# A change to a kernel

A Trainium2 kernel in Tile. Each change is traced through the code before it is run; then its result is given, and at the end why.

## The inputs

The reference program's inputs, by name, type and shape:

~~~text
L0_attn_x: float32 [8, 512, 128]
L0_attn_time_maa_x: float32 [1, 1, 128]
L0_attn_time_maa: float32 [4, 1, 1, 128]
L0_attn_time_maa_w1: float32 [128, 128]
L0_attn_time_maa_w2: float32 [4, 128, 32]
L0_attn_time_decay: float32 [1, 1, 128]
L0_attn_time_decay_w1: float32 [64, 128]
L0_attn_time_decay_w2: float32 [128, 64]
L0_attn_time_aaaaa: float32 [1, 1, 128]
L0_attn_time_aaa_w1: float32 [16, 128]
L0_attn_time_aaa_w2: float32 [128, 16]
L0_attn_time_kkk_w1: float32 [16, 128]
L0_attn_time_kkk_w2: float32 [128, 16]
L0_attn_gate_w1: float32 [128, 128]
L0_attn_gate_w2: float32 [128, 128]
L0_attn_time_misc_a: float32 [1, 1, 128]
L0_attn_ma_w1: float32 [16, 128]
L0_attn_ma_w2: float32 [128, 16]
L0_attn_time_misc_k: float32 [1, 1, 128]
L0_attn_mk_w1: float32 [16, 128]
L0_attn_mk_w2: float32 [128, 16]
L0_attn_receptance: float32 [128, 128]
L0_attn_key_w: float32 [128, 128]
L0_attn_value: float32 [128, 128]
L0_attn_output: float32 [128, 128]
L0_attn_ln_w: float32 [128]
L0_attn_ln_b: float32 [128]
L0_attn_time_faaaa: float32 [128]
L0_ffn_Wr: float32 [48, 128]
L0_ffn_W1: float32 [48, 4, 128, 128]
L0_ffn_b1: float32 [48, 4, 128]
L0_ffn_W2: float32 [48, 4, 128, 32]
L0_ffn_b2: float32 [48, 4, 32]
L1_attn_Wq: float32 [256, 128]
L1_attn_Wk: float32 [256, 128]
L1_attn_Wv: float32 [128, 128]
L1_attn_Wo: float32 [128, 128]
L1_ffn_Wg: float32 [128, 8]
L1_ffn_W1: float32 [8, 128, 512]
L1_ffn_b1: float32 [8, 512]
L1_ffn_W2: float32 [8, 512, 128]
L1_ffn_b2: float32 [8, 128]
L2_attn_qkv_w: float32 [128, 384]
L2_attn_qkv_b: float32 [384]
L2_attn_out_w: float32 [128, 128]
L2_attn_out_b: float32 [128]
L2_attn_g_attn: float32 [128]
L2_attn_b_attn: float32 [128]
L2_attn_g1: float32 [128]
L2_attn_b1: float32 [128]
L2_attn_g2: float32 [128]
L2_attn_b2: float32 [128]
L2_attn_w_ctx: float32 [128, 128]
L2_attn_w_x: float32 [128, 128]
L2_attn_b_inl: float32 [128]
L2_attn_ff_w1: float32 [128, 512]
L2_attn_ff_b1: float32 [512]
L2_attn_ff_w2: float32 [512, 128]
L2_attn_ff_b2: float32 [128]
L2_ffn_w1_w: float32 [512, 128]
L2_ffn_w1_s: float32 [512]
L2_ffn_w2_w: float32 [512, 128]
L2_ffn_w2_s: float32 [512]
L2_ffn_h1_w: float32 [512, 512]
L2_ffn_h1_s: float32 [512]
L2_ffn_h2_w: float32 [512, 512]
L2_ffn_h2_s: float32 [512]
L2_ffn_w3_w: float32 [128, 512]
L2_ffn_w3_s: float32 [128]
L3_attn_W_in: float32 [128, 812]
L3_attn_W_out: float32 [256, 128]
L3_attn_dt_bias: float32 [4]
L3_attn_B_bias: float32 [4, 128]
L3_attn_C_bias: float32 [4, 128]
L3_attn_B_norm_w: float32 [128]
L3_attn_C_norm_w: float32 [128]
L3_attn_D: float32 [4]
L3_ffn_Wq: float32 [128, 128]
L3_ffn_Wk: float32 [128, 128]
L3_ffn_Wv: float32 [128, 128]
L3_ffn_Wo: float32 [128, 128]
L3_ffn_Wff: float32 [128, 128]
~~~

## The kernel

This version passes the check below. Parts that the changes do not touch are left out, as marked.

~~~python
# ... lines 1 to 4 stand in the diff
from concourse import mybir
from concourse.masks import make_identity
F32 = mybir.dt.float32
BF16 = mybir.dt.bfloat16
I32 = mybir.dt.int32
U32 = mybir.dt.uint32
AF = mybir.ActivationFunctionType
ALU = mybir.AluOpType
AX = mybir.AxisListType
PSUM = bass.MemoryType.PSUM
DRAM = bass.MemoryType.DRAM
P = 128
B = 8
T = 512
C = 128
N = B * T
NT = N // P
JT = T // P
H = 16
LAG = 2
E0, CAP0 = 48, 128
E1, CAP1 = 8, 1024
FF1 = 512
NEG = -1.0e30
class Pack:
    def __init__(self):
        self.parts, self.at, self.n = [], {}, 0
    def add(self, name, a, row=0):
        assert a.ndim == 2 and row + a.shape[0] <= P
        self.parts.append((a, row, self.n))
        self.at[name] = (row, a.shape[0], self.n, a.shape[1])
        self.n += a.shape[1]
    def array(self):
        out = np.zeros((P, self.n), np.float32)
        for a, row, col in self.parts:
            out[row : row + a.shape[0], col : col + a.shape[1]] = a
        return out
class Consts:
    def __init__(self, tile_, at):
        self.t, self.at = tile_, at
    def __getitem__(self, name):
        row, rows, col, cols = self.at[name]
        return self.t[row : row + rows, col : col + cols]
def rows(v):
    return np.tile(np.asarray(v).reshape(1, -1), (P, 1))
def col(v):
    return np.asarray(v).reshape(-1, 1)
def bc(ap, axis, n):
    a = ap.unsqueeze(axis)
    shape = list(a.shape)
    shape[axis] = n
    return a.to_broadcast(shape)
class Kern:
    def __init__(self, ctx, tc):
        self.ctx, self.tc, self.nc = ctx, tc, tc.nc
        nc = self.nc
        self.pers = ctx.enter_context(tc.tile_pool(name="pers", bufs=1))
        self.ps = None
        self.dram = ctx.enter_context(tc.tile_pool(name="dram", bufs=1, space=DRAM))
        self.ident = self.pers.tile([P, P], F32, name="ident")
        make_identity(nc, self.ident)
        self.ones = self.pers.tile([P, P], F32, name="ones")
        nc.gpsimd.memset(self.ones, 1.0)
        self.n_evac = 0
    @contextmanager
    def banks(self, name, **bufs):
        with self.tc.tile_pool(name=name, bufs=1, space=PSUM) as pool:
            old, self.ps = self.ps, (pool, bufs)
            yield
            self.ps = old
    def psum(self, tag, shape):
        pool, bufs = self.ps
        return pool.tile(list(shape), F32, tag=tag, name=tag, bufs=bufs[tag])
    def pa(self, shape=(P, 512)):
        return self.psum("pa", shape)
    def pf(self, shape=(P, 512)):
        return self.psum("pf", shape)
    def pu(self, n):
        return self.psum("pu", (P, n, 512))
    def evac(self, out, in_):
        self.n_evac += 1
        if self.n_evac % 2:
            self.nc.scalar.copy(out, in_)
        else:
            self.nc.vector.tensor_copy(out, in_)
    def load_consts(self, pool, ap, at, name):
        t = pool.tile([P, ap.shape[1]], F32, name=name)
        self.nc.sync.dma_start(t, ap)
        return Consts(t, at)
# ... lines 94 to 97 left out
    def layernorm(self, pool, x, xn, eps, nt=NT, group=8):
        nc = self.nc
        s1 = pool.tile([P, nt], F32, name="ln_s1")
        ss = pool.tile([P, nt], F32, name="ln_ss")
        for g in range(0, nt, group):
# ... lines 103 to 106 left out
            sq = pool.tile([P, group, C], F32, name="ln_sq")
# ... lines 108 to 110 left out
        nc.scalar.activation(std, ss, AF.Sqrt, bias=eps, scale=1.0 / C)
# ... lines 112 to 115 left out
    def to_features(self, src, dst, nt=NT, scale=None, bias=None):
        nc = self.nc
        for g in range(0, nt, 4):
            ps = self.psum("pa" if "pa" in self.ps[1] else "pf", (P, 4, P))
            for i in range(4):
                nc.tensor.transpose(ps[:, i, :], src[:, g + i, :], self.ident)
            out = dst[:, g * P : (g + 4) * P]
            flat = ps.rearrange("p a b -> p (a b)")
            if scale is not None:
                nc.vector.tensor_scalar(out, flat, scale, bias, ALU.mult, ALU.add)
            else:
                self.evac(out, flat)
    def combine(self, pool, x, s, f_dram=None, f=None, x_dram=None):
        nc = self.nc
        G = 8
# ... lines 131 to 145 left out
    def causal(self, a, n=None, src=None):
        pattern = [[1, P]] if n is None else [[0, n], [1, P]]
        self.nc.gpsimd.affine_select(
            a, a if src is None else src, pattern, ALU.is_ge, 0.0, base=0, channel_multiplier=-1
        )
    def score(self, kT, qT, g, i0, n_heads, c0, m, q0, pu, stop=True):
        for i in range(n_heads):
            r = slice((i0 + i) * 32, (i0 + i) * 32 + 32)
            self.nc.tensor.matmul(
                pu[:, i, 0:m], kT[r, g, c0 : c0 + P], qT[r, g, q0 : q0 + m], start=True, stop=stop
            )
    def weigh(self, po, va, at_, i0, n_heads, q0, first, last):
        m = T - q0
        for i in range(n_heads):
            o = slice((i0 + i) * 32, (i0 + i) * 32 + 32)
            self.nc.tensor.matmul(
                po[o, q0:], va[:, i, :], at_[:, i, 0:m], start=first, stop=last
            )
    def normalize(self, pool, out, po, count=None, more=None):
        nc = self.nc
        oT = pool.tile([P, T], F32, name="oT_n")
        self.evac(oT, po)
        ps = self.pf((P, JT, P))
        for qt in range(JT):
# ... lines 170 to 172 left out
        den = pool.tile([P, JT, 4], F32, name="den")
# ... lines 174 to 183 left out
    def padded_values(self, pool, name, ones):
        bufs = [pool.tile([P, JT, H, 32], F32, name=f"{name}{i}") for i in range(2)]
        for t in bufs:
            self.nc.gpsimd.memset(t, 0.0)
            if ones:
                self.nc.gpsimd.memset(t[:, :, :, 8:9], 1.0)
        return bufs
    def project(self, pool, src, w, out, bias=None):
        nc = self.nc
        sT = pool.tile([P, JT * P], F32, name="proj_t")
        self.to_features(src, sT, nt=JT)
        ps = self.pf((P, JT, C))
        for i in range(JT):
            if bias is not None:
                nc.tensor.matmul(ps[:, i, :], self.ones[0:1, :], bias, start=True, stop=False)
            nc.tensor.matmul(ps[:, i, :], sT[:, i * P : (i + 1) * P], w, start=bias is None, stop=True)
        self.evac(out, ps)
        return sT
    def zero_dram(self, pool, d):
        z = pool.tile([P, 8, C], F32, name="zeros")
# ... lines 204 to 220 left out
    one = np.zeros((P, 1), np.float32)
    one[96] = 1.0
    p.add("wa_one", one)
    w2 = np.zeros((P, 3 * C), np.float32)
# ... lines 225 to 227 left out
    w2[96] = np.concatenate([g("time_decay").ravel(), g("time_aaaaa").ravel(), g("time_misc_a").ravel()])
# ... lines 229 to 233 left out
    one = np.zeros((64, 1), np.float32)
    one[48] = 1.0
    p.add("k_one", one)
    w2 = np.zeros((64, 2 * C), np.float32)
# ... lines 238 to 255 left out
def layer0(k, x, A, at):
# ... lines 257 to 260 left out
    with ExitStack() as ctx:
        ctx.enter_context(k.banks("l0p", pa=5, pf=3))
        pool = lambda name, bufs=1, **kw: ctx.enter_context(tc.tile_pool(name=name, bufs=bufs, **kw))
        cp = pool("l0c")
        cn = k.load_consts(cp, A["c0"], at, "c0")
        xT = cp.tile([P, B, T + 1], F32, name="xT0")
# ... lines 267 to 275 left out
        fp = pool("l0f", 1)
# ... lines 277 to 279 left out
        own = cp.tile([P, 4, C], F32, name="own0")
        for i, n in enumerate(("receptance", "key_w", "key_w", "value")):
            nc.gpsimd.tensor_copy(own[:, i, :], cn[n])
        def front(jt):
            G = fp.tile([P, B, C], F32, name="Gt", bufs=2)
            F = {n: fp.tile([P, B, C], F32, name=n) for n in ("Rt", "EWt", "Kt", "Vt", "KNt", "Bt")}
# ... lines 286 to 369 left out
        with tc.tile_pool(name="l0a", bufs=2) as tp, tc.tile_pool(name="l0a1", bufs=1) as tp1:
# ... lines 371 to 427 left out
        ep = pool("l0e", 2)
        bp = pool("l0b", 1)
        up = pool("l0u", 2)
# ... lines 431 to 493 left out
        for jt in range(JT):
            G, KE, S = ready
# ... lines 496 to 546 left out
                oT = bp.tile([P, 4, P], F32, name="oT")
# ... lines 548 to 555 left out
    with tc.tile_pool(name="l0z", bufs=2) as zp:
        k.combine(zp, x, x, f_dram=f_d, x_dram=x_tok)
def heads32(w, n):
    out = np.zeros((w.shape[0], 4, 4, 32), np.float32)
    out[:, :, :, :n] = w.reshape(w.shape[0], 4, 4, n)
    return out.reshape(w.shape[0], 4 * P)
# ... lines 562 to 578 left out
def choose1(k, cn, xT, idx, gate):
    nc, tc = k.nc, k.tc
    M = E1 * NT
    with tc.tile_pool(name="ch", bufs=1) as pool, tc.tile_pool(name="ch2", bufs=2) as pool2:
        tl = lambda name, shape, dt=F32: pool.tile([P, *shape], dt, name=name)
        ps = k.pf((P, NT, E1))
# ... lines 585 to 622 left out
        ps = k.pf()
# ... lines 624 to 654 left out
        ps = k.pf((P, E1, 2, 8))
# ... lines 656 to 665 left out
def layer1(k, x, A, at):
# ... lines 667 to 669 left out
    with ExitStack() as ctx:
        ctx.enter_context(k.banks("l1p", pu=3, pf=2))
        pool = lambda name, bufs=1, **kw: ctx.enter_context(tc.tile_pool(name=name, bufs=bufs, **kw))
        cp = pool("l1c")
        cn = k.load_consts(cp, A["c1"], at, "c1")
        xT = cp.tile([P, N], F32, name="xT1")
        s = cp.tile([P, NT, C], F32, name="s1")
        idx = cp.tile([P, E1, 8], I32, name="idx1")
        gate = cp.tile([P, E1, 8], F32, name="gate1")
        va2 = k.padded_values(cp, "va1", True)
        with tc.tile_pool(name="l1a", bufs=2) as tp, tc.tile_pool(name="l1a1", bufs=1) as tp1:
# ... lines 681 to 690 left out
        wp, ep, qp, sp, yp = (
            work.enter_context(tc.tile_pool(name="l1" + n, bufs=bufs))
            for n, bufs in (("w", 2), ("e", 2), ("q", 2), ("s", LAG + 2), ("y", 2))
        )
        def experts():
            for e in range(E1):
# ... lines 697 to 727 left out
                po = k.pu(2)
# ... lines 729 to 746 left out
        qk, vals = {}, {}
        def project_qk(b, g):
            if g == 0:
                qk[b] = qp.tile([P, 4, T], F32, name="qT"), qp.tile([P, 4, T], F32, name="kT")
            ps = k.pu(2)
            for i, w in enumerate(("Wq", "Wk")):
                nc.tensor.matmul(
                    ps[:, i, :], cn[w][:, g * P : (g + 1) * P], xT[:, b * T : (b + 1) * T], start=True, stop=True
                )
            nc.scalar.copy(qk[b][0][:, g, :], ps[:, 0, :])
            nc.vector.tensor_copy(qk[b][1][:, g, :], ps[:, 1, :])
        def values(b):
            va = va2[b % 2]
# ... lines 760 to 762 left out
            for j in range(JT):
                t0 = (b * JT + j) * P
                nc.tensor.matmul(pv[:, j, :], xT[:, t0 : t0 + P], cn["Wv"], start=True, stop=True)
# ... lines 766 to 768 left out
            for qt in range(JT):
                for kc in range(qt + 1):
                    nc.tensor.matmul(
                        ph[:, qt, :], k.half_causal if kc == qt else k.half, V[:, kc, :],
                        start=(kc == 0), stop=(kc == qt),
                    )
            nc.vector.tensor_copy(hb, ph)
            yb = yp.tile([P, JT, C], F32, name="yb1")
            vals[b] = va, hb, yb
        units = [(b, g, kc) for b in range(B) for g in range(4) for kc in range(JT)]
        held, po = {}, {}
        def sums(u):
            b, g, kc = units[u]
            va, hb, yb = vals[b]
            if kc == 0:
                po[0] = k.pf()
            k.weigh(po[0], va[:, kc, g * 4 : g * 4 + 4], held.pop(u), 0, 4, kc * P, kc == 0, kc == JT - 1)
            if kc < JT - 1:
                return
            gs = slice(g * 32, g * 32 + 32)
            k.normalize(yp, yb[:, :, gs], po[0], k.half_count, hb[:, :, gs])
            if g == 3:
                k.project(yp, yb, cn["Wo"], s[:, b * JT : (b + 1) * JT, :])
        side = experts()
        values(0)
        for g in range(4):
            project_qk(0, g)
        for u, (b, g, kc) in enumerate(units):
            qT, kT = qk[b]
            m = T - kc * P
            at_ = held[u] = sp.tile([P, 4, T], F32, name="at1")
            pairs = [(i, k.pu(2)) for i in (0, 2)]
            for i, pu in pairs:
                k.score(kT, qT, g, i, 2, kc * P, m, kc * P, pu)
            for i, pu in pairs:
                nc.scalar.activation(
                    at_[:, i : i + 2, 0:m], pu[:, :, 0:m], AF.Square, bias=k.rsqrt2, scale=32.0**-0.5
                )
            k.causal(at_[:, :, 0:P], 4)
            if u >= LAG:
                sums(u - LAG)
            if u % 2:
                next(side, None)
            if b + 1 < B and kc == 2:
                project_qk(b + 1, g)
            if b + 1 < B and (g, kc) == (3, 0):
                values(b + 1)
        for u in range(len(units) - LAG, len(units)):
            sums(u)
        for _ in side:
            pass
        work.close()
        zp = pool("l1z", 2)
# ... lines 822 to 849 stand in the diff
    q = Pack()
    for n in ("w1", "w2"):
        q.add(n, f(n + "_w").T)
    for n in ("h1", "h2", "w3"):
        m = f(n + "_w").T
        q.add(n, m.reshape(4, P, m.shape[1]).transpose(1, 0, 2).reshape(P, -1))
    for n in ("w1_s", "w2_s", "h1_s", "h2_s"):
# ... lines 857 to 1085 stand in the diff
ROUND = 1.5 * 2.0**23
NPAR = 44
def pack3(i):
    g = lambda n: np.asarray(i["L3_attn_" + n])
    w = g("W_in")
    p = Pack()
    p.add("zx", w[:, 0:512])
    p.add("bcp", w[:, 512:812])
    p.add("trap", w[:, 776:780])
    p.add("WbT", w[:, 512:640].T)
    p.add("WcT", w[:, 640:768].T)
    p.add("W_out", g("W_out").reshape(2, P, C).transpose(1, 0, 2).reshape(P, 2 * C))
    p.add("dt_bias", rows(g("dt_bias")))
    p.add("D", rows(g("D")))
    p.add("nw", rows(np.concatenate([g("B_norm_w"), g("C_norm_w")])))
    p.add("nwT", np.stack([g("B_norm_w"), g("C_norm_w")], 1))
    p.add("kq", rows(np.concatenate([g("B_bias").ravel(), g("C_bias").ravel()])))
    p.add("kqT", np.concatenate([g("B_bias").reshape(HM, C), g("C_bias").reshape(HM, C)]).T)
    f = lambda n: np.asarray(i["L3_ffn_" + n])
    q = Pack()
    for n in ("Wq", "Wk", "Wv", "Wff"):
        q.add(n, f(n))
    mask = np.zeros((P, 4), np.float32)
    wo = np.zeros((4, 4, 32, C), np.float32)
    for v in range(4):
        for s in range(4):
            mask[s * 32 + v * 8 : s * 32 + v * 8 + 8, v] = 1.0
            wo[v, s, 0:8] = f("Wo")[(4 * s + v) * 8 : (4 * s + v) * 8 + 8]
    q.add("own", mask)
    q.add("Wo", wo.reshape(4, P, C).transpose(1, 0, 2).reshape(P, 4 * C))
    return (p.at, q.at), {"c3": p.array(), "f3": q.array()}
def softplus(nc, pool, x):
    shape = list(x.shape)
    tl = lambda name: pool.tile(shape, F32, name=name)
    e, z, q, p = tl("sp_e"), tl("sp_z"), tl("sp_q"), tl("sp_p")
    nc.scalar.activation(e, x, AF.Abs)
    nc.scalar.activation(e, e, AF.Exp, scale=-1.0)
    nc.vector.tensor_scalar(z, e, 2.0, None, ALU.add)
    nc.vector.reciprocal(z, z)
# ... lines 1125 to 1132 left out
class Layer3:
    def __init__(self, k, ctx, x, A, at, out):
# ... lines 1135 to 1137 left out
        cp = self.pool("c")
        self.cn = k.load_consts(cp, A["c3"], at[0], "c3")
        self.fn = k.load_consts(cp, A["f3"], at[1], "f3")
        cn = self.cn
# ... lines 1142 to 1145 left out
        ps = k.pa()
# ... lines 1147 to 1154 left out
        self.own = cp.tile([P, 4], F32, name="own3")
        nc.vector.tensor_scalar(self.own, self.fn["own"], float(C) ** -0.5, None, ALU.mult)
        self.va2 = [cp.tile([P, JT, C + 24], F32, name=f"va3{i}") for i in range(2)]
        for t in self.va2:
            nc.gpsimd.memset(t, 0.0)
        self.sp2 = self.pool("p", 2)
        self.tp = self.pool("t", 2)
        self.ap = self.pool("a", 1)
        self.mp = self.pool("m", 2)
        self.ep = self.pool("e", LAG + 2)
        self.q = {}
    def layernorm(self, x, xn):
        k, nc = self.k, self.k.nc
        s1 = self.sp2.tile([P, JT], F32, name="s1")
        nc.vector.tensor_reduce(s1, x, AX.X, ALU.add)
        nc.vector.tensor_scalar(s1, s1, 1.0 / C, None, ALU.mult)
        nc.vector.tensor_tensor(xn, x, bc(s1, 2, C), ALU.subtract)
        r = self.rms(xn, JT, 1e-5)
        nc.vector.tensor_tensor(xn, xn, bc(r, 2, C), ALU.mult)
    def rms(self, x, n, eps, floor=False):
        nc = self.k.nc
        sq = self.tp.tile([P, n, C], F32, name="sq", bufs=1)
        nc.scalar.activation(sq, x, AF.Square)
        ss = self.sp2.tile([P, n], F32, name="ss")
        nc.vector.tensor_reduce(ss, sq, AX.X, ALU.add)
        if floor:
            nc.vector.tensor_scalar(ss, ss, eps * eps, None, ALU.max)
        else:
            nc.vector.tensor_scalar(ss, ss, 1.0 / C, eps, ALU.mult, ALU.add)
        r = self.sp2.tile([P, n], F32, name="rs")
        nc.gpsimd.tensor_tensor(r, ss, self.k.minus_half.to_broadcast([P, n]), ALU.pow)
        return r
    def begin(self, b):
        k, nc, cn, fn, tp = self.k, self.k.nc, self.cn, self.fn, self.tp
        bt = slice(b * JT, (b + 1) * JT)
        xn = tp.tile([P, JT, C], F32, name="xn3", bufs=1)
        self.layernorm(self.x[:, bt, :], xn)
        yield
        xT = tp.tile([P, T + 1], F32, name="xT3")
        nc.gpsimd.memset(xT[:, T:], 0.0)
        k.to_features(xn, xT, nt=JT)
        yield
        q = self.q[b] = {"xT": xT}
        q["qT"] = tp.tile([P, 4, T], F32, name="qT3")
        q["kT"] = tp.tile([P, T], F32, name="kT3")
        q["V"] = tp.tile([P, JT, C], F32, name="V3")
        ps = k.pa()
        nc.tensor.matmul(ps, fn["Wk"], xT[:, 0:T], start=True, stop=True)
        nc.scalar.copy(q["kT"], ps)
        ps = k.pa()
        nc.tensor.matmul(ps, fn["Wq"], xT[:, 0:T], start=True, stop=True)
        for v in range(4):
            if v % 2:
                nc.vector.tensor_scalar(q["qT"][:, v, :], ps, self.own[:, v : v + 1], None, ALU.mult)
# ... lines 1209 to 1211 left out
        ps = k.pa((P, JT, C))
        for jt in range(JT):
            nc.tensor.matmul(ps[:, jt, :], xT[:, jt * P : (jt + 1) * P], fn["Wv"], start=True, stop=True)
        k.evac(q["V"], ps)
        q["oT"] = tp.tile([P, 4, T], F32, name="oT3", bufs=1)
# ... lines 1217 to 1220 left out
        k, nc, cn, tp, ap = self.k, self.k.nc, self.cn, self.tp, self.ap
        xT = q["xT"]
# ... lines 1223 to 1242 left out
        sp = sm("sp3", 2, JT, HM)
# ... lines 1244 to 1249 left out
        src = ad.rearrange("p j h n -> p j (h n)")
# ... lines 1251 to 1257 left out
        ps = k.pa((P, 3, JT * HM))
# ... lines 1259 to 1284 left out
        W = JT * HM * NA
        ps = k.pa((P, JT, HM * NA))
        nc.tensor.matmul(ps, k.upto, src, start=True, stop=False)
# ... lines 1288 to 1302 left out
        of = lambda a: a.rearrange("p j h n -> p (j h n)")
        nc.scalar.activation(of(sin), t, AF.Sin)
        nc.scalar.activation(n, t, AF.Sin, scale=0.5)
# ... lines 1306 to 1310 left out
        k, nc, cn, mp, q = self.k, self.k.nc, self.cn, self.mp, self.q[b]
        v, xT = q["v"], q["xT"]
        tl = lambda name, *shape: mp.tile([P, *shape], F32, name=name)
        ps = k.pa()
# ... lines 1315 to 1321 left out
        bias = cn["kq"].rearrange("p (a h n) -> p a h n", a=2, h=HM)
# ... lines 1323 to 1331 left out
        ps = k.pa((P, HM, P))
# ... lines 1333 to 1355 left out
        ps = k.pa((P, HM, P))
# ... lines 1357 to 1372 left out
        py = k.pa((P, 2, HM, HP))
# ... lines 1374 to 1385 left out
        ps = k.pa((P, 2, P))
# ... lines 1387 to 1392 left out
        g, kc = divmod(u, JT)
        va = self.va2[b % 2]
        E, sm = q["held"].pop(u)
        heads = lambda a: a.rearrange("p (i v d) -> p i v d", v=4, d=8)[:, :, g, :]
# ... lines 1397 to 1400 left out
        po = q["po"][g]
# ... lines 1402 to 1410 left out
        g, kc = divmod(u, JT)
# ... lines 1412 to 1418 left out
        for n, pu in enumerate(pus):
            r = slice((i0 + n) * 32, (i0 + n) * 32 + 32)
            nc.tensor.matmul(pu, q["kT"][r, kc * P : (kc + 1) * P], q["qT"][r, g, :], start=True, stop=True)
        for n, pu in enumerate(pus):
# ... lines 1423 to 1426 left out
        k, nc, cn, fn, tp, q = self.k, self.k.nc, self.cn, self.fn, self.tp, self.q.pop(b)
        s = tp.tile([P, JT, C], F32, name="s3", bufs=1)
        ps = k.pa((P, JT, C))
# ... lines 1430 to 1438 left out
        ps = k.pa((P, JT, C))
        for qt in range(JT):
# ... lines 1441 to 1452 left out
        k.to_features(z, zT, nt=JT)
        yield
        f = tp.tile([P, JT, C], F32, name="f3", bufs=1)
        ps = k.pa((P, JT, C))
# ... lines 1457 to 1462 left out
        th = tp.tile([P, JT, C], F32, name="th3", bufs=1)
        nc.scalar.activation(th, f, AF.Tanh, scale=0.5)
        nc.vector.scalar_tensor_tensor(th, th, 1.0, f, ALU.add, ALU.mult)
        nc.vector.scalar_tensor_tensor(th, th, 0.25, s, ALU.mult, ALU.mult)
        bt = slice(b * JT, (b + 1) * JT)
# ... lines 1468 to 1470 left out
def layer3(k, x, A, at):
    with ExitStack() as ctx:
        ctx.enter_context(k.banks("l3p", pu=5, pf=1, pa=2))
        L = Layer3(k, ctx, x, A, at, k.out)
        ctx.enter_context(k.tc.manual_schedule(engines={mybir.EngineType.PE}))
        for _ in L.begin(0):
            pass
        U = 4 * JT
        HEAD = 4
# ... lines 1480 to 1513 left out
    k.eps5 = k.eps_tile(1e-5, "eps5")
    k.eps_gn = k.eps_tile(0.00064, "eps_gn")
    k.rsqrt2 = k.eps_tile(0.5**0.5, "rsqrt2")
    k.minus_half = k.eps_tile(-0.5, "minus_half")
# ... lines 1518 to 1580 left out
~~~

## The check

Each version is built for the chip and then run in the instruction-level simulator with its race detector on. The run must end, and the outputs must be finite and agree with the reference within bounds. A version can fail by a data race, a semaphore race, a deadlock, NaN or inf, wrong values, a read of memory that it has not written, or a refusal by the build. The simulator fills memory that was never written with NaN and refuses most reads of bytes that still belong to an earlier tile. Tile gives a tile its slot at its first write; tiles of one tag take their slots in the order in which the code first writes them, while other ready work may be reordered; a deadlock over slots is found when the kernel is built.

## Change 1, to the kernel above

~~~diff
--- before.py
+++ after.py
@@ -1,4 +1,5 @@
 from contextlib import ExitStack, contextmanager
+from itertools import chain
 import numpy as np
 import concourse.bass as bass
 import concourse.tile as tile
@@ -822,28 +823,35 @@
         k.combine(zp, x, s, f_dram=f_d)
 FF2 = 512
 ITERS = 8
-def bias32(v, n, fill=0.0):
-    out = np.zeros((4, 32, 4), np.float32)
-    out[:, :n, :] = v.reshape(4, 4, n).transpose(1, 2, 0)
-    out[:, n, :] = fill
-    return out.reshape(P, 4)
+def strips2(w):
+    out = np.zeros((w.shape[0], 2, 4, 32), np.float32)
+    out[:, :, :, :16] = w.reshape(w.shape[0], 2, 4, 16)
+    return out.reshape(w.shape[0], 2 * P)
 def pack2(i):
     g = lambda n: np.asarray(i["L2_attn_" + n])
     w, b = g("qkv_w"), g("qkv_b")
     p = Pack()
-    p.add("Wq", heads32(w[:, 0:C], 8))
-    p.add("Wk", heads32(w[:, C : 2 * C], 8))
+    p.add("Wq", strips2(w[:, 0:C]))
+    p.add("Wk", strips2(w[:, C : 2 * C]))
     p.add("Wv", w[:, 2 * C :])
-    p.add("bq", bias32(b[0:C], 8))
-    p.add("bk", bias32(b[C : 2 * C], 8, -1.0))
+    one = np.zeros((4, 32, 2), np.float32)
+    for v in range(2):
+        one[:, v * 8 : v * 8 + 8, v] = 1.0
+    one = one.reshape(P, 2)
+    p.add("own", one)
+    bq, bk = (strips2(b[None, n * C : (n + 1) * C]).reshape(2, P).T for n in range(2))
+    p.add("bq", np.stack([np.where(one[:, v] > 0, bq[:, t], 0.0) for t in range(2) for v in range(2)], 1))
+    bk = bk.copy()
+    bk[16::32] = -1.0
+    p.add("bk", bk)
     p.add("bv", rows(b[2 * C :]))
     for n in ("out_w", "w_ctx", "w_x", "ff_w1"):
         p.add(n, g(n))
-    p.add("out_b", g("out_b").reshape(1, C))
+    p.add("out_b", rows(g("out_b")))
     p.add("out_bc", col(g("out_b")))
     p.add("ff_w2", g("ff_w2").reshape(4, P, C).transpose(1, 0, 2).reshape(P, 4 * C))
     p.add("ff_b1", g("ff_b1").reshape(4, P).T)
-    p.add("ff_b2", g("ff_b2").reshape(1, C))
+    p.add("ff_b2", rows(g("ff_b2")))
     for n in ("g_attn", "b_attn", "g1", "b1", "g2", "b2", "b_inl"):
         p.add(n, col(g(n)))
     f = lambda n: np.asarray(i["L2_ffn_" + n])
@@ -857,229 +865,314 @@
         q.add(n, f(n).reshape(4, P).T)
     q.add("w3_s", rows(f("w3_s")))
     return (p.at, q.at), {"c2": p.array(), "f2": q.array()}
-def ffn2(k, A, at, xn, f):
-    nc, tc = k.nc, k.tc
-    with ExitStack() as ctx:
-        fp = ctx.enter_context(tc.tile_pool(name="l2f", bufs=1))
-        cn = k.load_consts(fp, A["f2"], at, "f2")
-        tp = ctx.enter_context(tc.tile_pool(name="l2t", bufs=2))
-        def hidden(src, w, scale, dst):
+class BySequence:
+    def layernorm(self, x, xn):
+        nc = self.k.nc
+        s1 = self.sp2.tile([P, JT], F32, name="s1")
+        nc.vector.tensor_reduce(s1, x, AX.X, ALU.add)
+        nc.vector.tensor_scalar(s1, s1, 1.0 / C, None, ALU.mult)
+        nc.vector.tensor_tensor(xn, x, bc(s1, 2, C), ALU.subtract)
+        r, v = self.rms(xn, JT, 1e-5)
+        nc.vector.tensor_tensor(xn, xn, bc(r, 2, C), ALU.mult)
+        return r, v
+    def power(self, v):
+        r = self.sp2.tile(list(v.shape), F32, name="rs")
+        self.k.nc.gpsimd.tensor_tensor(r, v, self.k.minus_half.to_broadcast(list(v.shape)), ALU.pow)
+        return r
+    def rms(self, x, n, eps, floor=False):
+        nc = self.k.nc
+        sq = self.tp.tile([P, n, C], F32, name="sq", bufs=1)
+        nc.scalar.activation(sq, x, AF.Square)
+        ss = self.sp2.tile([P, n], F32, name="ss")
+        nc.vector.tensor_reduce(ss, sq, AX.X, ALU.add)
+        if floor:
+            nc.vector.tensor_scalar(ss, ss, eps * eps, None, ALU.max)
+        else:
+            nc.vector.tensor_scalar(ss, ss, 1.0 / C, eps, ALU.mult, ALU.add)
+        return self.power(ss), ss
+class Layer2(BySequence):
+    def __init__(self, k, ctx, x, A, at):
+        self.k, self.x = k, x
+        nc, tc = k.nc, k.tc
+        pool = lambda name, bufs=1: ctx.enter_context(tc.tile_pool(name="l2" + name, bufs=bufs))
+        cp = pool("c")
+        self.cn = cn = k.load_consts(cp, A["c2"], at[0], "c2")
+        self.fn = fn = k.load_consts(cp, A["f2"], at[1], "f2")
+        self.half_s = cp.tile([P, 4], F32, name="half_s")
+        nc.vector.tensor_scalar(self.half_s, fn["w1_s"], 0.5, None, ALU.mult)
+        self.both_s = cp.tile([P, 4], F32, name="both_s")
+        nc.vector.tensor_tensor(self.both_s, self.half_s, fn["w2_s"], ALU.mult)
+        self.out_bc = cp.tile([P, 1], F32, name="out_bc")
+        nc.vector.tensor_scalar(self.out_bc, cn["out_bc"], 100.0, None, ALU.mult)
+        self.g1 = cp.tile([P, 2], F32, name="g1_2")
+        nc.vector.tensor_scalar(self.g1[:, 0:1], cn["g1"], 100.0, None, ALU.mult)
+        nc.vector.tensor_scalar(self.g1[:, 1:2], cn["b1"], 100.0, None, ALU.mult)
+        self.va2 = [cp.tile([P, JT, H * 9 + 23], F32, name=f"va2{i}") for i in range(2)]
+        for t in self.va2:
+            nc.gpsimd.memset(t, 0.0)
+            nc.gpsimd.memset(self.by_head(t)[:, :, :, 8:9], 1.0)
+        self.mpad = [cp.tile([P, JT, P], F32, name=f"mpad{i}") for i in range(2)]
+        for t in self.mpad:
+            nc.gpsimd.memset(t, 0.0)
+        self.sp2 = pool("p", 2)
+        self.tp = pool("t", 2)
+        self.ep = pool("e", LAG + 2)
+        self.q = {}
+    @staticmethod
+    def by_head(va):
+        return va[:, :, 0 : H * 9].rearrange("p j (h d) -> p j h d", d=9)
+    def begin(self, b):
+        k, nc, cn, tp = self.k, self.k.nc, self.cn, self.tp
+        q = self.q[b] = {}
+        bt = slice(b * JT, (b + 1) * JT)
+        xn = q["xn"] = tp.tile([P, JT, C], F32, name="xn2", bufs=3)
+        r, v = self.layernorm(self.x[:, bt, :], xn)
+        w = self.sp2.tile([P, JT], F32, name="w2")
+        nc.vector.tensor_scalar(w, v, -1e-5, None, ALU.add)
+        nc.vector.tensor_tensor(w, w, r, ALU.mult)
+        nc.vector.tensor_tensor(w, w, r, ALU.mult)
+        nc.vector.tensor_scalar(w, w, 1e-5, None, ALU.add)
+        r = self.power(w)
+        h = tp.tile([P, JT, C], F32, name="h2", bufs=1)
+        nc.vector.tensor_tensor(h, xn, bc(r, 2, C), ALU.mult)
+        yield
+        q["xT"] = tp.tile([P, T], F32, name="xT2", bufs=1)
+        k.to_features(xn, q["xT"], nt=JT)
+        yield
+        xa = tp.tile([P, T], F32, name="xa2", bufs=1)
+        k.to_features(h, xa, nt=JT, scale=cn["g_attn"], bias=cn["b_attn"])
+        nc.gpsimd.tensor_tensor(xn, xn, bc(cn["out_b"], 1, JT), ALU.add)
+        yield
+        q["qT"] = tp.tile([P, 4, T], F32, name="qT2")
+        q["kT"] = tp.tile([P, 2, T], F32, name="kT2")
+        for t in range(2):
+            ts = slice(t * P, (t + 1) * P)
+            ps = k.pa()
+            nc.tensor.matmul(ps, cn["Wk"][:, ts], xa, start=True, stop=True)
+            nc.scalar.activation(q["kT"][:, t, :], ps, AF.Identity, bias=cn["bk"][:, t : t + 1])
+            ps = k.pa()
+            nc.tensor.matmul(ps, cn["Wq"][:, ts], xa, start=True, stop=True)
+            for v in range(2):
+                g = 2 * t + v
+                own, bq = cn["own"][:, v : v + 1], cn["bq"][:, g : g + 1]
+                if v:
+                    nc.vector.tensor_scalar(q["qT"][:, g, :], ps, own, bq, ALU.mult, ALU.add)
+                else:
+                    nc.scalar.activation(q["qT"][:, g, :], ps, AF.Identity, scale=own, bias=bq)
+            yield
+        ps = k.pa((P, JT, C))
+        for j in range(JT):
+            nc.tensor.matmul(ps[:, j, :], xa[:, j * P : (j + 1) * P], cn["Wv"], start=True, stop=True)
+        nc.vector.tensor_tensor(
+            self.by_head(self.va2[b % 2])[:, :, :, 0:8], ps.rearrange("p j (h d) -> p j h d", d=8),
+            bc(cn["bv"].rearrange("p (h d) -> p h d", d=8), 1, JT), ALU.add,
+        )
+        q["yb"] = tp.tile([P, JT, C], F32, name="yb2")
+        yield
+    def ffn(self, b):
+        k, nc, fn, tp = self.k, self.k.nc, self.fn, self.tp
+        q = self.q[b]
+        hid = lambda: tp.tile([P, 4, T], F32, name="hid2", bufs=3)
+        hA = hid()
+        for o in range(4):
+            os = slice(o * P, (o + 1) * P)
+            p1, p2 = k.pa(), k.pa()
+            nc.tensor.matmul(p1, fn["w1"][:, os], q["xT"], start=True, stop=True)
+            nc.tensor.matmul(p2, fn["w2"][:, os], q["xT"], start=True, stop=True)
+            th = tp.tile([P, T], F32, name="th2")
+            nc.scalar.activation(th, p1, AF.Tanh, scale=self.half_s[:, o : o + 1])
+            nc.vector.scalar_tensor_tensor(th, th, 1.0, p1, ALU.add, ALU.mult)
+            nc.vector.scalar_tensor_tensor(hA[:, o, :], p2, self.both_s[:, o : o + 1], th, ALU.mult, ALU.mult)
+            yield
+        for n in ("h1", "h2"):
+            src, hA = hA, hid()
             for o in range(4):
                 ps = k.pa()
                 for i in range(4):
                     c0 = i * FF2 + o * P
-                    nc.tensor.matmul(ps, w[:, c0 : c0 + P], src[:, i, :], start=(i == 0), stop=(i == 3))
-                nc.scalar.activation(dst[:, o, :], ps, AF.Gelu, scale=scale[:, o : o + 1])
-        hA = {}
-        def gated(b):
-            xT = tp.tile([P, T], F32, name="xT2")
-            k.to_features(xn[:, b * JT : (b + 1) * JT, :], xT, nt=JT)
-            hA[b] = tp.tile([P, 4, T], F32, name="hA2")
+                    nc.tensor.matmul(ps, fn[n][:, c0 : c0 + P], src[:, i, :], start=(i == 0), stop=(i == 3))
+                nc.scalar.activation(hA[:, o, :], ps, AF.Gelu, scale=fn[n + "_s"][:, o : o + 1])
+            yield
+        f = q["f"] = tp.tile([P, JT, C], F32, name="f2", bufs=3)
+        ps = k.pa((P, JT, C))
+        for j in range(JT):
+            for i in range(4):
+                nc.tensor.matmul(
+                    ps[:, j, :], hA[:, i, j * P : (j + 1) * P], fn["w3"][:, i * C : (i + 1) * C],
+                    start=(i == 0), stop=(i == 3),
+                )
+        nc.vector.tensor_tensor(f, ps, bc(fn["w3_s"], 1, JT), ALU.mult)
+        yield
+    def strip_scores(self, a, b, g, c0, m, q0, pu, i0, stop=True):
+        for n in range(2):
+            r = slice((i0 + n) * 32, (i0 + n) * 32 + 32)
+            self.k.nc.tensor.matmul(pu[:, n, 0:m], a[r, c0 : c0 + P], b[r, q0 : q0 + m], start=True, stop=stop)
+    def maxima(self, b, g, qt):
+        k, nc, q = self.k, self.k.nc, self.q[b]
+        qT, kT = q["qT"][:, g, :], q["kT"][:, g // 2, :]
+        m = (qt + 1) * P
+        pairs = [(i, k.pu(2)) for i in (0, 2)]
+        for i, pu in pairs:
+            self.strip_scores(qT, kT, g, qt * P, m, 0, pu, i, stop=False)
+        for i, pu in pairs:
+            for w in range(2):
+                nc.tensor.matmul(pu[:, w, qt * P : m], k.ident_b, k.neg_b, start=False, stop=True)
+        for i, pu in pairs:
+            top = self.mpad[g % 2][:, qt, :].rearrange("p (i c) -> p i c", c=32)
+            nc.vector.tensor_reduce(top[:, i : i + 2, 16], pu[:, :, 0:m], AX.X, ALU.max)
+    def put_maxima(self, b, g):
+        k, nc, qT = self.k, self.k.nc, self.q[b]["qT"][:, g, :]
+        ps = k.pa((P, JT, P))
+        for t in range(JT):
+            nc.tensor.transpose(ps[:, t, :], self.mpad[g % 2][:, t, :], k.ident)
+        nc.vector.tensor_tensor(qT, qT, ps.rearrange("p a b -> p (a b)"), ALU.add)
+    def weights(self, b, g, kc):
+        k, nc, q = self.k, self.k.nc, self.q[b]
+        m = T - kc * P
+        at_ = self.ep.tile([P, 4, T], F32, name="at2")
+        pairs = [(i, k.pu(2)) for i in (0, 2)]
+        for i, pu in pairs:
+            self.strip_scores(q["kT"][:, g // 2, :], q["qT"][:, g, :], g, kc * P, m, kc * P, pu, i)
+        for i, pu in pairs:
+            nc.scalar.activation(at_[:, i : i + 2, 0:m], pu[:, :, 0:m], AF.Exp, scale=8.0**-0.5)
+        k.causal(at_[:, :, 0:P], 4)
+        return at_
+    def sums(self, b, g, kc, at_):
+        k, nc, cn, tp, q = self.k, self.k.nc, self.cn, self.tp, self.q[b]
+        va = self.va2[b % 2]
+        if kc == 0:
+            q["po"] = k.pf()
+        po = q["po"]
+        heads = [8 * (g // 2) + 2 * i + g % 2 for i in range(4)]
+        for i, h in enumerate(heads):
+            nc.tensor.matmul(
+                po[i * 32 : i * 32 + 32, kc * P :], va[:, kc, h * 9 : h * 9 + 32], at_[:, i, 0 : T - kc * P],
+                start=(kc == 0), stop=(kc == JT - 1),
+            )
+        if kc == JT - 1:
+            q["oT"] = tp.tile([P, T], F32, name="oT2")
+            k.evac(q["oT"], po)
+    def group(self, b, g):
+        k, nc, cn, tp, q = self.k, self.k.nc, self.cn, self.tp, self.q[b]
+        oT = q["oT"]
+        ps = k.pa((P, JT, P))
+        for qt in range(JT):
+            nc.tensor.transpose(ps[:, qt, :], oT[:, qt * P : (qt + 1) * P], k.ident)
+        v = ps.rearrange("p t (h d) -> p t h d", d=32)
+        den = self.sp2.tile([P, JT, 4], F32, name="den2")
+        nc.vector.reciprocal(den, v[:, :, :, 8])
+        o = q["yb"].rearrange("p t (a i v d) -> p t a i v d", a=2, i=4, v=2)[:, :, g // 2, :, g % 2, :]
+        nc.vector.tensor_tensor(o, v[:, :, :, 0:8], bc(den, 3, 8), ALU.mult)
+        yield
+        if g < 3:
+            return
+        sT = tp.tile([P, T], F32, name="yT2", bufs=1)
+        k.to_features(q["yb"], sT, nt=JT)
+        yield
+        ps = k.pa((P, JT, C))
+        for j in range(JT):
+            nc.tensor.matmul(ps[:, j, :], sT[:, j * P : (j + 1) * P], cn["out_w"], start=True, stop=True)
+        nc.vector.tensor_tensor(q["xn"], q["xn"], ps, ALU.add)
+        ps = k.pa()
+        nc.tensor.matmul(ps, cn["out_w"], sT, start=True, stop=True)
+        q["ctx"] = tp.tile([P, T], F32, name="ctx2")
+        nc.scalar.activation(q["ctx"], ps, AF.Identity, bias=self.out_bc, scale=100.0)
+        yield
+    def rest(self, b):
+        k, nc, cn, tp, q = self.k, self.k.nc, self.cn, self.tp, self.q.pop(b)
+        xn = q["xn"]
+        h = tp.tile([P, JT, C], F32, name="hr2", bufs=1)
+        X = [tp.tile([P, T], F32, name=f"X2_{i}") for i in range(2)]
+        self.layernorm(xn, h)
+        yield
+        yield
+        k.to_features(h, X[0], nt=JT, scale=self.g1[:, 0:1], bias=self.g1[:, 1:2])
+        yield
+        for it in range(ITERS):
+            now, then = X[it % 2], X[1 - it % 2]
+            ps = k.pa()
+            nc.tensor.matmul(ps, cn["w_ctx"], q["ctx"], start=True, stop=False)
+            nc.tensor.matmul(ps, cn["w_x"], now, start=False, stop=True)
+            u = tp.tile([P, T], F32, name="u2")
+            nc.scalar.activation(u, ps, AF.Tanh, bias=cn["b_inl"], scale=0.01)
+            if it == 0:
+                nc.vector.scalar_tensor_tensor(then, now, 0.99, u, ALU.mult, ALU.add)
+            else:
+                nc.vector.scalar_tensor_tensor(then, then, -0.9 / 1.89, now, ALU.mult, ALU.add)
+                nc.vector.scalar_tensor_tensor(then, then, 1.89, u, ALU.mult, ALU.add)
+            yield
+        last, hT = X[ITERS % 2], X[1 - ITERS % 2]
+        ps = k.pa((P, JT, P))
+        for j in range(JT):
+            nc.tensor.transpose(ps[:, j, :], last[:, j * P : (j + 1) * P], k.ident)
+        nc.vector.scalar_tensor_tensor(xn, ps, 0.01, xn, ALU.mult, ALU.add)
+        self.layernorm(xn, h)
+        yield
+        yield
+        k.to_features(h, hT, nt=JT, scale=cn["g2"], bias=cn["b2"])
+        nc.gpsimd.tensor_tensor(xn, xn, bc(cn["ff_b2"], 1, JT), ALU.add)
+        yield
+        hid = tp.tile([P, 4, T], F32, name="hid2", bufs=3)
+        for o in range(4):
+            ps = k.pa()
+            nc.tensor.matmul(ps, cn["ff_w1"][:, o * P : (o + 1) * P], hT, start=True, stop=True)
+            nc.scalar.activation(hid[:, o, :], ps, AF.Gelu, bias=cn["ff_b1"][:, o : o + 1])
+        yield
+        ps = k.pa((P, JT, C))
+        for j in range(JT):
             for o in range(4):
-                os = slice(o * P, (o + 1) * P)
-                p1, p2 = k.pa(), k.pf()
-                nc.tensor.matmul(p1, cn["w1"][:, os], xT, start=True, stop=True)
-                nc.tensor.matmul(p2, cn["w2"][:, os], xT, start=True, stop=True)
-                sg = tp.tile([P, T], F32, name="sg2", bufs=3)
-                nc.scalar.activation(sg, p1, AF.Silu, scale=cn["w1_s"][:, o : o + 1])
-                nc.vector.scalar_tensor_tensor(
-                    hA[b][:, o, :], p2, cn["w2_s"][:, o : o + 1], sg, ALU.mult, ALU.mult
+                nc.tensor.matmul(
+                    ps[:, j, :], hid[:, o, j * P : (j + 1) * P], cn["ff_w2"][:, o * C : (o + 1) * C],
+                    start=(o == 0), stop=(o == 3),
                 )
-        gated(0)
-        for b in range(B):
-            if b + 1 < B:
-                gated(b + 1)
-            h1 = tp.tile([P, 4, T], F32, name="h1")
-            h2 = tp.tile([P, 4, T], F32, name="h2")
-            hidden(hA.pop(b), cn["h1"], cn["h1_s"], h1)
-            hidden(h1, cn["h2"], cn["h2_s"], h2)
-            ps = k.pf((P, JT, C))
-            for j in range(JT):
-                for i in range(4):
-                    nc.tensor.matmul(
-                        ps[:, j, :], h2[:, i, j * P : (j + 1) * P], cn["w3"][:, i * C : (i + 1) * C],
-                        start=(i == 0), stop=(i == 3),
-                    )
-            nc.vector.tensor_tensor(f[:, b * JT : (b + 1) * JT, :], ps, bc(cn["w3_s"], 1, JT), ALU.mult)
-def attention2(k, cn, xn, xT, ctxT):
-    nc, tc = k.nc, k.tc
+        nc.vector.tensor_tensor(xn, xn, ps, ALU.add)
+        f = q["f"]
+        th = tp.tile([P, JT, C], F32, name="th2")
+        nc.scalar.activation(th, f, AF.Tanh, scale=0.5)
+        nc.vector.scalar_tensor_tensor(th, th, 1.0, f, ALU.add, ALU.mult)
+        nc.vector.scalar_tensor_tensor(th, th, 0.5, xn, ALU.mult, ALU.mult)
+        x = self.x[:, b * JT : (b + 1) * JT, :]
+        nc.gpsimd.tensor_tensor(x, x, th, ALU.add)
+        yield
+def layer2(k, x, A, at):
     with ExitStack() as ctx:
-        pool = lambda name, bufs=1: ctx.enter_context(tc.tile_pool(name=name, bufs=bufs))
-        ap = pool("l2a")
-        va2 = k.padded_values(ap, "va2", True)
-        mpad = [ap.tile([P, JT, P], F32, name=f"mpad{i}") for i in range(2)]
-        for m in mpad:
-            nc.gpsimd.memset(m, 0.0)
-        out_bc = ap.tile([P, 1], F32, name="out_bc")
-        nc.vector.tensor_scalar(out_bc, cn["out_bc"], 100.0, None, ALU.mult)
-        qp = pool("l2q", 2)
-        sp = pool("l2s", LAG + 2)
-        yp = pool("l2y", 2)
-        qk, vals = {}, {}
-        def project_qk(b, g):
-            if g == 0:
-                qk[b] = qp.tile([P, 4, T], F32, name="qT2"), qp.tile([P, 4, T], F32, name="kT2")
-            ps = k.pu(2)
-            for i, n in enumerate("qk"):
-                nc.tensor.matmul(
-                    ps[:, i, :], cn["W" + n][:, g * P : (g + 1) * P], xT[:, b * T : (b + 1) * T],
-                    start=True, stop=True,
-                )
-            nc.scalar.activation(qk[b][0][:, g, :], ps[:, 0, :], AF.Identity, bias=cn["bq"][:, g : g + 1])
-            nc.vector.tensor_scalar(qk[b][1][:, g, :], ps[:, 1, :], cn["bk"][:, g : g + 1], None, ALU.add)
-        def values(b):
-            va = va2[b % 2]
-            ps = k.pf((P, JT, C))
-            for j in range(JT):
-                t0 = (b * JT + j) * P
-                nc.tensor.matmul(ps[:, j, :], xT[:, t0 : t0 + P], cn["Wv"], start=True, stop=True)
-            nc.vector.tensor_tensor(
-                va[:, :, :, 0:8], ps.rearrange("p j (h d) -> p j h d", d=8),
-                bc(cn["bv"].rearrange("p (h d) -> p h d", d=8), 1, JT), ALU.add,
-            )
-            vals[b] = va, yp.tile([P, JT, C], F32, name="yb2")
-        def maxima(b, g, qt):
-            qT, kT = qk[b]
-            m = (qt + 1) * P
-            pairs = [(i, k.pu(2)) for i in (0, 2)]
-            for i, pu in pairs:
-                k.score(qT, kT, g, i, 2, qt * P, m, 0, pu, stop=False)
-            for i, pu in pairs:
-                for w in range(2):
-                    nc.tensor.matmul(pu[:, w, qt * P : m], k.ident_b, k.neg_b, start=False, stop=True)
-            for i, pu in pairs:
-                top = mpad[g % 2][:, qt, :].rearrange("p (i c) -> p i c", c=32)
-                nc.vector.tensor_reduce(top[:, i : i + 2, 8], pu[:, :, 0:m], AX.X, ALU.max)
-            if qt == JT - 1:
-                ps = k.pf((P, JT, P))
-                for t in range(JT):
-                    nc.tensor.transpose(ps[:, t, :], mpad[g % 2][:, t, :], k.ident)
-                nc.vector.tensor_tensor(
-                    qT[:, g, :], qT[:, g, :], ps.rearrange("p a b -> p (a b)"), ALU.add
-                )
-        def weights(b, g, kc):
-            qT, kT = qk[b]
-            m = T - kc * P
-            at_ = sp.tile([P, 4, T], F32, name="at2")
-            pairs = [(i, k.pu(2)) for i in (0, 2)]
-            for i, pu in pairs:
-                k.score(kT, qT, g, i, 2, kc * P, m, kc * P, pu)
-            for i, pu in pairs:
-                nc.scalar.activation(at_[:, i : i + 2, 0:m], pu[:, :, 0:m], AF.Exp, scale=8.0**-0.5)
-            k.causal(at_[:, :, 0:P], 4)
-            return at_
-        def sums(u):
-            b, g, kc = units[u]
-            va, yb = vals[b]
-            if kc == 0:
-                po[0] = k.pf()
-            k.weigh(po[0], va[:, kc, g * 4 : g * 4 + 4], held.pop(u), 0, 4, kc * P, kc == 0, kc == JT - 1)
-            if kc < JT - 1:
-                return
-            k.normalize(yp, yb[:, :, g * 32 : g * 32 + 32], po[0])
-            if g < 3:
-                return
-            o = yp.tile([P, JT, C], F32, name="o2")
-            sT = k.project(yp, yb, cn["out_w"], o, cn["out_b"])
-            bt = slice(b * JT, (b + 1) * JT)
-            nc.gpsimd.tensor_tensor(xn[:, bt, :], xn[:, bt, :], o, ALU.add)
-            ps = k.pf()
-            nc.tensor.matmul(ps, cn["out_w"], sT, start=True, stop=True)
-            nc.scalar.activation(ctxT[:, b * T : (b + 1) * T], ps, AF.Identity, bias=out_bc, scale=100.0)
+        ctx.enter_context(k.banks("l2p", pu=2, pf=1, pa=3))
+        L = Layer2(k, ctx, x, A, at)
         units = [(b, g, kc) for b in range(B) for g in range(4) for kc in range(JT)]
-        held, po = {}, {}
-        values(0)
-        for g in range(4):
-            project_qk(0, g)
+        held = {}
+        ctx.enter_context(k.tc.manual_schedule(engines={mybir.EngineType.PE}))
+        for _ in L.begin(0):
+            pass
         for qt in range(JT):
-            maxima(0, 0, qt)
-        for u, (b, g, kc) in enumerate(units):
-            held[u] = weights(b, g, kc)
+            L.maxima(0, 0, qt)
+        for _ in L.ffn(0):
+            pass
+        L.put_maxima(0, 0)
+        U = 4 * JT
+        front = back = iter(())
+        for u in range(len(units) + LAG):
+            b, n = divmod(u, U)
+            if u < len(units):
+                held[u] = L.weights(*units[u])
+            next(back, None)
+            if n == 1 and b + 1 < B:
+                front = chain(L.begin(b + 1), L.ffn(b + 1))
+            next(front, None)
             if u + JT < len(units):
-                maxima(*units[u + JT])
+                mb, g, qt = units[u + JT]
+                L.maxima(mb, g, qt)
+            next(back if u % 2 else front, None)
             if u >= LAG:
-                sums(u - LAG)
-            if b + 1 < B and kc == 1:
-                project_qk(b + 1, g)
-            if b + 1 < B and (g, kc) == (3, 0):
-                values(b + 1)
-        for u in range(len(units) - LAG, len(units)):
-            sums(u)
-def layer2(k, x, A, at):
-    nc, tc = k.nc, k.tc
-    with tc.tile_pool(name="l2c", bufs=1) as cp:
-        xn = cp.tile([P, NT, C], F32, name="xn2")
-        f = cp.tile([P, NT, C], F32, name="f2o")
-        xT = cp.tile([P, N], F32, name="xaT2")
-        cn = k.load_consts(cp, A["c2"], at[0], "c2")
-        ctxT = cp.tile([P, N], F32, name="ctxT2")
-        with k.banks("l2p", pa=5, pf=3):
-            with tc.tile_pool(name="l2n", bufs=2) as tp, tc.tile_pool(name="l2n1", bufs=1) as tp1:
-                k.layernorm(tp, x, xn, k.eps5)
-                h = tp1.tile([P, NT, C], F32, name="hn2")
-                k.layernorm(tp, xn, h, k.eps5)
-                k.to_features(h, xT, scale=cn["g_attn"], bias=cn["b_attn"])
-            ffn2(k, A, at[1], xn, f)
-        with k.banks("l2q", pu=3, pf=2):
-            attention2(k, cn, xn, xT, ctxT)
-        with (
-            k.banks("l2r", pa=5, pf=3),
-            tc.tile_pool(name="l2r", bufs=1) as rp,
-            tc.tile_pool(name="l2rt", bufs=2) as tp,
-            tc.tile_pool(name="l2ru", bufs=4) as up,
-        ):
-            g1 = rp.tile([P, 2], F32, name="g1_2")
-            nc.vector.tensor_scalar(g1[:, 0:1], cn["g1"], 100.0, None, ALU.mult)
-            nc.vector.tensor_scalar(g1[:, 1:2], cn["b1"], 100.0, None, ALU.mult)
-            h = rp.tile([P, NT, C], F32, name="h2n")
-            X = [rp.tile([P, N], F32, name=f"X2_{i}") for i in range(2)]
-            k.layernorm(tp, xn, h, k.eps5)
-            k.to_features(h, X[0], scale=g1[:, 0:1], bias=g1[:, 1:2])
-            for it in range(ITERS):
-                now, then = X[it % 2], X[1 - it % 2]
-                for b in range(B):
-                    tk = slice(b * T, (b + 1) * T)
-                    ps = k.pa()
-                    nc.tensor.matmul(ps, cn["w_ctx"], ctxT[:, tk], start=True, stop=False)
-                    nc.tensor.matmul(ps, cn["w_x"], now[:, tk], start=False, stop=True)
-                    u = up.tile([P, T], F32, name="u2")
-                    nc.scalar.activation(u, ps, AF.Tanh, bias=cn["b_inl"], scale=0.01)
-                    if it == 0:
-                        nc.vector.scalar_tensor_tensor(then[:, tk], now[:, tk], 0.99, u, ALU.mult, ALU.add)
-                    else:
-                        nc.vector.scalar_tensor_tensor(
-                            then[:, tk], then[:, tk], -0.9 / 1.89, now[:, tk], ALU.mult, ALU.add
-                        )
-                        nc.vector.scalar_tensor_tensor(then[:, tk], then[:, tk], 1.89, u, ALU.mult, ALU.add)
-            last, hT = X[ITERS % 2], X[1 - ITERS % 2]
-            for b in range(B):
-                bt = slice(b * JT, (b + 1) * JT)
-                ps = k.pa((P, JT, P))
-                for j in range(JT):
-                    nc.tensor.transpose(ps[:, j, :], last[:, (b * JT + j) * P : (b * JT + j + 1) * P], k.ident)
-                nc.vector.scalar_tensor_tensor(xn[:, bt, :], ps, 0.01, xn[:, bt, :], ALU.mult, ALU.add)
-            k.layernorm(tp, xn, h, k.eps5)
-            k.to_features(h, hT, scale=cn["g2"], bias=cn["b2"])
-            for b in range(B):
-                hid = tp.tile([P, 4, T], F32, name="hid2")
-                for o in range(4):
-                    ps = k.pa()
-                    nc.tensor.matmul(
-                        ps, cn["ff_w1"][:, o * P : (o + 1) * P], hT[:, b * T : (b + 1) * T], start=True, stop=True
-                    )
-                    nc.scalar.activation(hid[:, o, :], ps, AF.Gelu, bias=cn["ff_b1"][:, o : o + 1])
-                ps = k.pf((P, JT, C))
-                for j in range(JT):
-                    nc.tensor.matmul(ps[:, j, :], k.ones[0:1, :], cn["ff_b2"], start=True, stop=False)
-                    for o in range(4):
-                        nc.tensor.matmul(
-                            ps[:, j, :], hid[:, o, j * P : (j + 1) * P], cn["ff_w2"][:, o * C : (o + 1) * C],
-                            start=False, stop=(o == 3),
-                        )
-                bt = slice(b * JT, (b + 1) * JT)
-                nc.vector.tensor_tensor(xn[:, bt, :], xn[:, bt, :], ps, ALU.add)
-        with tc.tile_pool(name="l2z", bufs=2) as zp:
-            k.combine(zp, x, xn, f=f)
+                wb, g, kc = units[u - LAG]
+                L.sums(wb, g, kc, held.pop(u - LAG))
+                if kc == JT - 1:
+                    back = chain(L.group(wb, g), back)
+                    if g == 3:
+                        back = chain(back, L.rest(wb))
+            if u % JT == JT - 1 and u + 1 < len(units):
+                L.put_maxima(*units[u + 1][0:2])
+        for _ in back:
+            pass
 HM, HP = 4, 64
 NA = 32
 TWO_PI = (6.28125, 0.0019350051879882812, 3.0199159819567e-07)
~~~

### Trace

1. Hunks in diff order.
- Import: adds `chain`.
- `pack2`: `Wq`/`Wk` become two tiles of four 32-row strips with two heads per strip. Adds `own`; the −1 row moves to 16; `out_b` and `ff_b2` become `rows`.
- `BySequence`: per-sequence layernorm, with tags `s1`, `ss`, `rs`, `sq`.
- `Layer2`: `va2` is `[P,4,167]`. New generators `begin`, `ffn`, `group`, `rest` use pool `tp`. `combine` is written inline.
- `layer2`: banks `pu=2, pf=1, pa=3`, PE in program order, generators `front` and `back`.

2. PSUM space. `pu` takes 2×2 banks, `pf` 1 and `pa` 3, which is 8 of 8.

3. SBUF space per partition.
- `c2` is 2452 columns (9808 B), `f2` 5776 columns (23104 B), `va2` 5344 B, `mpad` 4096 B: about 42 KiB.
- `tp` in KiB: xn2 6, sq 2, h2 2, xT2 2, xa2 2, qT2 16, kT2 8, yb2 4, hid2 24, th2 4, f2 6, oT2 4, yT2 2, ctx2 4, hr2 2, X2 8, u2 4, total 100.
- `at2` is 4×8 = 32 and `x` is 16.
- The sum is about 190 KiB plus small persistent tiles whose full list is left out. The Trainium skill, "SBUF — State Buffer", gives about 208 KiB usable, so some 18 KiB remain for those small tiles.

4. Head mapping.
- Strip `i` of tile `t` holds columns 64t+16i to 64t+16i+15, which are heads 8t+2i+v.
- `own[:, v]` keeps rows 8v..8v+7 of q, and `bq` is stacked in the order g = 2t+v.
- `heads = [8*(g//2)+2*i+g%2]` and the `(a i v d)` view of `yb` give the same index.
- Row 16 of q is 0 until `put_maxima` adds the transposed column 16 of `mpad`. Row 16 of k is −1, since `bk[16::32] = -1.0` sits over zero weights.
- The score becomes qk − max, for the right head.

5. Does the value window overrun? For h=15, `h*9 : h*9+32` is 135:167, and the width is `H*9+23` = 167. All bytes are memset first. Column 8 of each window is the ones column that `v[:, :, :, 8]` reads. Columns 9..31 only produce finite rows that nothing uses.

6. `front`, with n = u mod 16.
- `begin` has 6 yields and `ffn` 4+2+1 = 7.
- Advances are one per u plus one on even u: n=1 step 1; n=2 steps 2,3; n=3 step 4; n=4 steps 5,6; n=5 step 7; n=6 steps 8,9; n=7 step 10; n=8 steps 11,12; n=9 step 13.
- `maxima(b+1,0,0)` first runs at n=12, after qT and kT are written at n=3 and n=4.
- `va2[(b+1)%2]` is rewritten at n=4, and the last `sums` of b−1 came at n=1.
- `xT` is taken at step 2, before `xn += out_b` at step 3, so the FFN sees the plain norm.

7. `back`.
- Groups are queued at n=5, 9, 13 and at n=1 of the next sequence. Advances are one per u plus one on odd u.
- `rest` has 2+1+8+2+1+1+1 = 16 yields.
- For b, running during b+1: n=2,3 `group(b,3)` three steps; n=4 rest 1; n=5 rest 2,3; n=6 group; n=7 rest 4,5; n=8 rest 6; n=9 rest 7,8; n=10 group; n=11 rest 9,10; n=12 rest 11; n=13 rest 12,13; n=14 group; n=15 rest 14,15; next n=0 rest 16.
- `group` reads `q["oT"]` one trip after `sums` sets it and three trips before it is replaced.
- `self.q.pop(b)` at n=4 follows the last use of `self.q[b]`.
- At u=129 the last `group` and `rest(7)` are queued, and `for _ in back` drains them.

8. Can a slot wait on later code?
- `xn2` (3 slots): xn(b) is first written at n=1 of b−1 and last read at n=0 of b+2. xn(b+3) is written at n=1 of b+2, one trip later.
- `f2` (3): f(b) is read at n=0 of b+2, and f(b+3) is written at n=9.
- `hid2` (3): `ffn` holds at most source and destination during n=5..9; `rest` holds one at n=15..0.
- `qT2`/`kT2` (2): b−1 is finished at its n=15.
- `yb2` (2): written from n=6 of b, read at n=3 of b+1.
- `xT2` (1): written at n=2, last read at step 10 (n=7). `xa2` is done at n=4.
- `hr2` (1): last read at n=15, next written at n=4.
- `at2` (4): three are live with LAG=2.
- `rs` (2): `r` is consumed before the second `power`.
- `pa` and `pu` tiles are consumed in the step that makes them; `ffn` holds two of three `pa`.
- `pf` (1): `k.evac(q["oT"], po)` at kc=3 precedes the next `k.pf()`.
Every release lies earlier in program order, so the fixed PE order forms no cycle.

9. `mpad` order. At u=3, `maxima(0,1,3)` precedes `put_maxima(0,1)`, which precedes `weights(0,1,0)` at u=4. At u=15 the same holds for (1,0). `mpad[g%2]` is rewritten two groups later, after its transposes in program order.

10. Accumulation bits. The Trainium skill, "PSUM — Partial Sum Buffer", says a first matmul clears bits over its bank and written quadrants, and warns against two open groups there.
- In `sums` each head owns a quadrant, and `start=(kc == 0)` covers all 512 columns.
- In the `ps[:, j, :]` loops, group j ends before j+1 starts.
- In `maxima` each `pu[:, n]` is its own bank, and the mask matmul adds onto columns that were just written.
- The two row strips of a pair go to different banks, which keeps to that page's rule on row tiles.

11. Operands. Each `scalar_tensor_tensor` has one PSUM tensor (`p1`, `p2` or `ps`). GpSimd touches only SBUF tiles (`xn`, `x`, `th`, `out_b`, `ff_b2`, `ss`, `w` among them). The `Wq` result is read by both ScalarE and VectorE in one bank of one tile, and Tile serializes such a pair.

12. Arithmetic.
- Second norm: var(xn) = (v−1e-5)·r², then +1e-5 and power −0.5; the mean of `xn` is zero.
- Silu: (tanh(½s·p1)+1)·p1·½·w1_s·w2_s·p2 equals the old product.
- `ff_b2` is added after `layernorm(xn, h)` has read `xn`.
- The iteration and `last, hT` = X[0], X[1] are unchanged.
- The ending computes x += silu(f)·xn. The body of `combine` is left out, so the factor 0.5 here against the 0.25 in `Layer3` cannot be compared from the printed lines; 0.5 is the exact silu factor.

13. Weighing. No fault was followed to a failure. The open points are the unseen persistent SBUF tiles and the unseen `combine`. The riskiest new access is the reuse of `xn2`: `bufs=3` closes it, together with step 16 of `rest` being traced by `next(back, None)` at n=0, before `begin` runs at n=1. The forecast is that the version builds, ends and agrees with the reference.

Verdict before the run: it passes the check (chance of passing: 73 in 100).

### Result

The version passed the check.

## Why change 1 passed

A near version deadlocked:

~~~text
DeadlockException: Deadlock detected!
Tile xn2_13379 (needed by I-13383, InstTensorTensor from kernel.py::874) is waiting for a slot of tag 'xn2' (without tag= or offset=, a tile's tag is its name) of pool 'l2t' (bufs=3); all of that tag's slots are held by xn2_11767, xn2_12015, xn2_12647.
If the tiles on a line above must be live at the same time, raise bufs= for their tag or give some of them another tag.
  line 1670, in kernel: with tile.TileContext(nc) as tc:
~~~

From that version to this one:

~~~diff
--- before.py
+++ after.py
@@ -1162,5 +1162,5 @@
                 mb, g, qt = units[u + JT]
                 L.maxima(mb, g, qt)
-            next(front, None)
+            next(back if u % 2 else front, None)
             if u >= LAG:
                 wb, g, kc = units[u - LAG]
~~~

The tightest place is the three slots of `xn2`. Per sequence `back` must run 22 steps: 1+1+1+3 from `group` and 16 from `rest`. With `next(back if u % 2 else front, None)` it gets 16+8 = 24 advances. So step 16 of `rest(0)`, the last reader of the first `xn`, is traced at u=32, before `begin(3)` writes the fourth `xn` at u=33.

The near version had `next(front, None)` there, which leaves `back` 16 advances. At u=33 `rest(0)` has done 10 of its 16 steps and would end at u=44. The message shows this state: xn2_13379 waits with `bufs=3` while three tiles hold the slots, by the count above those of sequences 0, 1 and 2. Line 874, which the message gives for I-13383, is the subtract in `layernorm`, the first write of `xn`.

The rule comes from the message and the code: a first write needs a free slot, and a slot is freed only after its tile's last access. The order of first writes within a tag closes a cycle: the `sq` tile of `begin(3)` is computed from the waiting `xn` and must be written before the `sq` tile of step 12 of `rest(0)`, on which step 16 depends. A second path likely runs through `manual_schedule(engines={mybir.EngineType.PE})`: the transposes of the waiting `xn` stand on PE ahead of the remaining matmuls of `rest(0)`, which the release needs. Tile found this while building, so no program existed. The passing version on a chip: not run.

The trace in hindsight. Steps 7 and 8 decided it: they placed step 16 of `rest` at n=0, one trip before `begin` writes `xn2` at n=1, and step 13 named this the riskiest reuse. The yields, trips and space sums recount as written.

Step 11 is false in "Each `scalar_tensor_tensor` has one PSUM tensor": three of the eight in `Layer2` have one and five have none. The limit of at most one holds.

Step 3 rested on left-out persistent tiles and step 12 on the left-out `combine`. The result settles both for the check: the build found space, and the factor 0.5 agrees with the reference.

To carry over. When generators are interleaved by `next()` calls under a fixed PE order, count each generator's yields against the advances it gets per sequence. Then check that, for each tag, the last read of tile b is traced before the first write of tile b+bufs.
